# A change to a kernel

A Trainium2 kernel in raw Bass. Each change is traced through the code before it is run; then its result is given, and at the end why.

## The inputs

From the reference program:

~~~python
kernel_name = 'mk_perceiver_d2_seqx_r8_117eb7'
~~~

The reference program's inputs, by name, type and shape:

~~~text
x: float32 [2, 128, 128]
ctx_1024: float32 [2, 2048, 128]
mask_BxS2_ik0: int32 [2, 2048]
L0_xattn_Wq: float32 [128, 128]
L0_xattn_bq: float32 [128]
L0_xattn_Wk: float32 [128, 128]
L0_xattn_bk: float32 [128]
L0_xattn_Wv: float32 [128, 128]
L0_xattn_bv: float32 [128]
L0_xattn_Wo: float32 [128, 128]
L0_xattn_bo: float32 [128]
L0_attn_Wq: float32 [128, 128]
L0_attn_Wk: float32 [128, 128]
L0_attn_Wv: float32 [128, 128]
L0_attn_Wo: float32 [128, 128]
L0_ffn_Wr: float32 [128, 8]
L0_ffn_br: float32 [8]
L0_ffn_W1: float32 [8, 128, 512]
L0_ffn_b1: float32 [8, 512]
L0_ffn_W2: float32 [8, 512, 128]
L0_ffn_b2: float32 [8, 128]
L1_xattn_Wq: float32 [128, 128]
L1_xattn_Wkv: float32 [128, 256]
L1_xattn_Wproj: float32 [128, 128]
L1_xattn_bproj: float32 [128]
L1_attn_W_in: float32 [128, 512]
L1_attn_b_in: float32 [512]
L1_attn_conv_w: float32 [256, 1, 4]
L1_attn_conv_b: float32 [256]
L1_attn_W_bc: float32 [256, 512]
L1_attn_b_bc: float32 [512]
L1_attn_log_decay: float32 [256]
L1_attn_W_out: float32 [256, 128]
L1_attn_b_out: float32 [128]
L1_ffn_w_gate: float32 [512, 128]
L1_ffn_w_up: float32 [512, 128]
L1_ffn_w_down: float32 [128, 512]
~~~

## The kernel

This version passes the check below. Parts that the changes do not touch are left out, as marked.

~~~python
import concourse.bass as bass
from concourse import mybir
from contextlib import ExitStack
import numpy as np
ALU = mybir.AluOpType
ACT = mybir.ActivationFunctionType
AX = mybir.AxisListType
F32 = mybir.dt.float32
BF16 = mybir.dt.bfloat16
I32 = mybir.dt.int32
U32 = mybir.dt.uint32
P = 128
B = 2
H, DH = 16, 8
G = 4
J = H // G
CTX = 2048
NT = CTX // P
NS = 2
E, SLOTS, CAP = 8, 32, 20
HC = 4
# ... lines 22 to 29 stand in the diff
    at, out = 0, {}
    for name, w in widths.items():
        out[name] = (at, at + w)
# ... lines 33 to 42 stand in the diff
SCAN, SCAN_W = columns(win=4 * P, bin=4, cw=8, cb=2, bbc=4, ld=2, wout=2 * P, wbc=8 * P)
FFN, FFN_W = columns(gate=4 * P, up=4 * P, down=4 * P)
def program(nc, d):
    with ExitStack() as ctx:
        def sb(name, shape, dt=F32):
            return ctx.enter_context(nc.sbuf_tensor(name, shape, dt))
        def ps(name, shape, dt=F32):
            return ctx.enter_context(nc.psum_tensor(name, shape, dt))
        made = {}
        def sem(name):
# ... lines 53 to 59 stand in the diff
        first = sb("first", [P, FIRST_W])
# ... lines 61 to 67 stand in the diff
        w2 = sb("w2", [P, E * HC, P])
        cross = sb("cross", [P, CROSS_W])
        scanw = sb("scanw", [P, SCAN_W])
        ffn = sb("ffn", [P, FFN_W])
        mask = sb("mask", [B * NT, P], I32)
        def part(t, table, name):
            a, b = table[name]
            return t[:, a:b]
        def tile(t, b):
            return t[:, b * P:(b + 1) * P]
        ident = part(const, CONST, "ident")
# ... lines 79 to 84 stand in the diff
        neghalf = sb("neghalf", [P, B])
        stats = sb("stats", [P, B, 6])
        mv = sb("mv", [P, B, 2])
        veps = sb("veps", [P, B])
# ... lines 89 to 91 left out
        QT = sb("QT", [P, B, P])
        KT = sb("KT", [P, B * NS, P])
        QB = sb("QB", [P, B, J, P])
        KB = sb("KB", [P, B * NS, J, P])
        rope = sb("rope", [P, 2, 2, P])
        VA = sb("VA", [P, B, H, 32])
        VB = sb("VB", [P, B, H, 32])
        VX = sb("VX", [P, B * NS, H, 32])
        MX = sb("MX", [P, B, NS, G, J])
        R = sb("R", [P, B, G, 32])
        EX = sb("EX", [P, B, J, P])
# ... lines 103 to 108 stand in the diff
        PR = blocks[:, 0:4]
        PT = blocks[:, 4:8]
        keepm = sb("keepm", [B * NT, P])
        act32 = sb("act32", [B * NT, 1])
# ... lines 113 to 177 left out
        wabs = sb("wabs", [P, 3])
        wjunk = sb("wjunk", [P, HC * P])
# ... lines 180 to 197 left out
        sh = sb("sh", [P, B])
        banks = ps("banks", [P, 8, 512])
        S = banks[:, 0:4, :]
        T = banks[:, 4:6, :]
        O = banks[:, 6, :]
        D = banks[:, 7, :]
        def bank(half, g):
            return banks[:, 4 * half + g, :]
        def quarter(t, g):
            return t[32 * g:32 * g + 32]
# ... lines 208 to 210 left out
        def _(e):
            e.dma_start(X[:, :, :], d["x"].rearrange("b t c -> t b c")).then_inc(sem("x_in"), 16)
# ... lines 213 to 215 left out
            e.dma_start(woA[:, :], d["woA"]).then_inc(sem("attn_in"), 16)
            e.dma_start(selfw[:, :], d["selfw"]).then_inc(sem("attn_in"), 16)
            e.dma_start(cross[:, :], d["cross"]).then_inc(sem("attn_in"), 16)
# ... lines 219 to 224 left out
            e.dma_start(scanw[:, :], d["scanw"]).then_inc(sem("late_in"), 16)
            e.dma_start(ffn[:, :], d["ffn"]).then_inc(sem("late_in"), 16)
# ... lines 227 to 243 left out
            for b in range(B):
                e.wait_ge(sem("x_out"), b + 1)
                e.dma_start(d["out"][b], X[:, b, :]).then_inc(sem("stored"), 16)
            e.wait_ge(sem("stored"), 32)
        @block.gpsimd
        def _(e):
            e.memset(neghalf[:, :], -0.5).then_inc(sem("pool_const"), 1)
            e.memset(ones[:, :], 1.0).then_inc(sem("pool_const"), 1)
            e.memset(fours[:, :], 4.0).then_inc(sem("pool_const"), 1)
            e.memset(onesb[:, :], 1.0).then_inc(sem("pool_const"), 1)
# ... lines 254 to 262 stand in the diff
            def power(n):
                for b in range(B):
                    e.wait_ge(sem("veps"), B * n + b + 1)
# ... lines 266 to 280 stand in the diff
            e.tensor_scalar(bbc2[:, :], part(scanw, SCAN, "bbc")[:, 2:4], 2.0, None, ALU.mult).then_inc(sem("scan_const"), 1)
            for k in range(4):
                e.tensor_scalar(taps[:, k, :], ident, part(scanw, SCAN, "cw")[:, 4 + k:5 + k], None, ALU.mult)\
                    .then_inc(sem("scan_const"), 1)
            e.wait_ge(sem("wscale"), 1)
            for m in range(3):
                w = ffn[:, m * HC * P:(m + 1) * HC * P]
# ... lines 288 to 291 left out
                e.tensor_scalar(wtmp[:, :], wtmp[:, :], MAGIC, 1.0, ALU.subtract, ALU.min).then_inc(sem("w_round"), 1)
                e.wait_ge(sem("w_round"), 3 * m + 2)
                e.tensor_scalar(wq3[:, m, :], wtmp[:, :], -1.0, None, ALU.max).then_inc(sem("w_round"), 1)
            e.wait_ge(sem("avec"), 1)
            e.wait_ge(sem("pool_zero"), ZEROED)
            for ct in range(2):
                for b in range(B):
# ... lines 299 to 305 stand in the diff
        def _(e):
            e.dma_start(const[:, :], d["const"]).then_inc(sem("const_in"), 16)
            e.wait_ge(sem("const_in"), 16)
            e.activation(constb[:, :], const[:, 0:CONSTB_W], ACT.Copy).then_inc(sem("constb"), 1)
            def exps(p, u, half, order, bias=0.0):
                for k, g in enumerate(order):
                    e.wait_ge(sem(f"ks{u}"), upto(p, "ks", k + 1, u))
                    e.activation(PX[:, u, g, :], bank(half, g), ACT.Exp, bias=bias).then_inc(sem(f"ex{u}"), 1)
            def heads_out(p, b, source):
                e.wait_ge(sem("pv"), upto(p, "pv", b + 1))
                e.activation(OS[:, b, :], source, ACT.Copy).then_inc(sem("os"), 1)
            def heads_turned(p, b, source):
# ... lines 318 to 329 stand in the diff
            e.wait_ge(sem("A_k"), 1)
            e.activation(KT[:, 0:B, :].rearrange("p b k -> p (b k)"), O[:, 0:B * P], ACT.Identity,
                         bias=part(first, FIRST, "bk")).then_inc(sem("kt"), 1)
            e.wait_ge(sem("pool_zero"), ZEROED)
            for b in range(B):
                e.wait_ge(sem("A_v"), B)
                e.activation(VA[:, b, :, 0:DH], S[:, 1, b * P:(b + 1) * P].rearrange("p (h d) -> p h d", d=DH),
                             ACT.Copy).then_inc(sem("va"), 1)
            for b in range(B):
                xn_transposed(0, b)
            for b in range(B):
                e.wait_ge(sem("A_q"), b + 1)
                e.activation(QT[:, b, :], T[:, b, P:2 * P], ACT.Identity,
                             bias=part(first, FIRST, "bq")).then_inc(sem("qt"), 1)
            attention("A_")
            for b in range(B):
                xn_transposed(1, b)
# ... lines 347 to 359 stand in the diff
            e.activation(lg[:, :, :], lg[:, :, :], ACT.Exp).then_inc(sem("C_exp"), 1)
            e.wait_ge(sem("D_k"), 1)
            e.wait_ge(sem("D_v"), 1)
            e.activation(KT[:, :, :].rearrange("p t k -> p (t k)"), O[:, :], ACT.Copy).then_inc(sem("kt"), 1)
            for s in range(B * NS):
                e.activation(VX[:, s, :, 0:DH], D[:, s * P:(s + 1) * P].rearrange("p (h d) -> p h d", d=DH),
                             ACT.Copy).then_inc(sem("va"), 1)
            e.wait_ge(sem("late_in"), 32)
            e.activation(avec[:, 0:2], part(scanw, SCAN, "ld"), ACT.Exp).then_inc(sem("decay_exp"), 1)
            for b in range(B):
                e.wait_ge(sem("C_buf"), b + 1)
                e.activation(buf[:, :, b, :], T[:, b, 0:E * SLOTS].rearrange("p (e s) -> p e s", e=E),
# ... lines 372 to 383 left out
            for b in range(B):
                e.wait_ge(sem("D_q"), b + 1)
                e.activation(QT[:, b, :], T[:, b, P:2 * P], ACT.Copy).then_inc(sem("qt"), 1)
            many = e.value_load(most[0:1, 0:1], min_val=0, max_val=NT)
            e.wait_ge(sem("D_bias"), 2)
            exps("D_", 0, 0, range(G), biasK[:, 0:1])
            exps("D_", 1, 0, range(G), biasK[:, 1:2])
            heads_out("D_", 0, bank(0, 0))
            exps("D_", 2, 1, range(G), biasK[:, 2:3])
            exps("D_", 3, 0, LAST, biasK[:, 3:4])
# ... lines 394 to 420 left out
            e.wait_ge(sem("E_conv"), 1)
            e.activation(th[:, 0, :], conv[:, :, :].rearrange("p b t -> p (b t)"), ACT.Tanh,
                         scale=0.5).then_inc(sem("E_th"), 1)
            for b in range(B):
                e.wait_ge(sem("F_gate"), 2 * b + 1)
                e.wait_ge(sem("F_ch"), 1)
                e.activation(thf[:, b, :], S[:, 2 * b, :], ACT.Tanh, scale=ch[:, b:b + 1]).then_inc(sem("F_th"), 1)
            e.wait_ge(sem("F_hqt"), 1)
            e.activation(hqT[:, 0, :, :].rearrange("p h t -> p (h t)"),
                         T[:, 0, :].bitcast(BF16)[:, 0:HC * P], ACT.Copy).then_inc(sem("F_hqs"), 1)
        @block.vector
        def _(e):
            count = [0]
            def link(ins):
                count[0] += 1
                ins.then_inc(sem("dve_step"), 1)
                e.wait_ge(sem("dve_step"), count[0])
# ... lines 438 to 441 left out
            def residual(p, b):
                source = S[:, b, 0:P] if p == "C_" else bank(b, 3)[:, 0:P]
# ... lines 444 to 456 left out
            def greatest(p, u, half, out):
                for k in range(2):
                    e.wait_ge(sem(f"qs{u}"), upto(p, "qs", 2 * k + 2, u))
                    last = e.tensor_reduce(out[:, 2 * k:2 * k + 2, :],
                                           banks[:, 4 * half + 2 * k:4 * half + 2 * k + 2, :].rearrange(
                                               "p g (j k) -> p g j k", j=J), AX.X, ALU.max, negate=True)
                    last.then_inc(sem(f"mx{u}"), 1)
            def shifts(p, b, source):
                e.wait_ge(sem("mt"), upto(p, "mt", b + 1))
                e.tensor_tensor(EX[:, b, :, :], source.unsqueeze(1).to_broadcast([P, J, P]),
                                rowed.unsqueeze(2).to_broadcast([P, J, P]), ALU.mult).then_inc(sem("sh"), 1)
            def normalised(p, b, source, scale_by=None):
                e.wait_ge(sem("z"), upto(p, "z", b + 1))
                z = source.rearrange("p (h r) -> p h r", h=H)
                link(e.reciprocal(RSUM[:, b, :], z[:, :, DH]))
                r = RSUM[:, b, :].unsqueeze(2).to_broadcast([P, H, DH])
                if scale_by is None:
                    e.tensor_tensor(att[:, b, :, :], z[:, :, 0:DH], r, ALU.mult).then_inc(sem("att"), 1)
# ... lines 475 to 490 stand in the diff
                    meanwhile()
                normalise(n, 1)
            def first_batch(p):
                residual(p, 0)
                moments(0)
            def both_batches(p, n, factor=None):
                if factor is None:
                    e.wait_ge(sem("out"), upto(p, "out", B))
                    link(e.tensor_tensor(X[:, :, :], X[:, :, :], projected, ALU.add))
# ... lines 500 to 520 left out
            def spread(p, t):
                e.tensor_tensor(KB[:, t, :, :], KT[:, t, :].unsqueeze(1).to_broadcast([P, J, P]),
                                headed.unsqueeze(2).to_broadcast([P, J, P]), ALU.mult).then_inc(sem("kb"), 1)
            def kept_tiles():
# ... lines 525 to 527 left out
                e.tensor_scalar(actv[:, :], part(const, CONST, "tile")[0:B * NT], act32[:, 0:1], None, ALU.mult).then_inc(sem("act"), 1)
                e.tensor_scalar(actb[:, :], part(const, CONST, "batch")[0:B * NT], act32[:, 0:1], None, ALU.mult).then_inc(sem("act"), 1)
# ... lines 530 to 535 left out
            def tile_list():
# ... lines 537 to 543 left out
                link(last)
                link(e.tensor_scalar(idf[:, :, :], lst[:, :, :], 1.0, 1.0, ALU.max, ALU.subtract))
                e.tensor_copy(ids[:, :, :], idf[:, :, :]).then_inc(sem("list_made"), 1)
                link(e.tensor_scalar(have[:, :, :], lst[:, :, 0:NS], 0.0, None, ALU.is_gt))
                link(e.tensor_scalar(anyk[:, :], cnt[:, :], 1.0, None, ALU.min))
                link(e.reciprocal(ranyk[:, :], anyk[:, :]))
                link(e.tensor_tensor(nanf[:, :], ranyk[:, :], anyk[:, :], ALU.mult))
            for b in range(B):
                moments(b)
# ... lines 553 to 563 stand in the diff
                turned = (S[:, 0, :], S[:, 2, :]) if b == 0 else (O, D)
                for k, (source, name, out) in enumerate(zip(turned, ("B_k", "B_q"), (KT[:, b, :], QT[:, b, :]))):
                    e.wait_ge(sem(name), b + 1)
# ... lines 567 to 579 stand in the diff
                link(e.tensor_scalar(wmean[:, :], O[:, 0:3], 1.0 / (HC * P * P), EPS, ALU.mult, ALU.max))
                e.reciprocal(wscale[:, :], wmean[:, :]).then_inc(sem("wscale"), 1)
            def decay_vector():
                e.wait_ge(sem("decay_exp"), 1)
                link(e.tensor_scalar(avec[:, 0:2], avec[:, 0:2], 1.0, None, ALU.add))
                e.reciprocal(avec[:, 2:4], avec[:, 0:2]).then_inc(sem("avec"), 1)
            def keys_of_D():
# ... lines 587 to 594 left out
                e.wait_ge(sem("kt"), upto("D_", "kt", 1))
# ... lines 596 to 612 left out
            ex = part(const, CONST, "expert")
# ... lines 614 to 652 left out
            def general(b):
# ... lines 654 to 658 left out
                with e.Fori(0, NT) as i:
                    with e.If(n > i):
# ... lines 661 to 681 left out
                        for half in range(2):
                            e.wait_ge(sem(f"g_t{b}"), 2 * i + (half + 1))
# ... lines 684 to 700 left out
            def joined(b):
                e.wait_ge(sem(f"mx{NS * b}"), upto("D_", "mx", 2, NS * b))
                e.wait_ge(sem(f"mx{NS * b + 1}"), upto("D_", "mx", 2, NS * b + 1))
                e.tensor_tensor(R[:, b, :, 0:J], MX[:, b, 0, :, :], MX[:, b, 1, :, :], ALU.min).then_inc(sem("D_mj"), 1)
# ... lines 705 to 712 left out
                e.wait_ge(sem("attT"), upto("D_", "attT", B))
# ... lines 714 to 719 left out
            for k in range(3):
                ins = e.scalar_tensor_tensor(conv[:, :, :], upad[:, 0, :, k:k + P], cw[:, k:k + 1], conv[:, :, :],
# ... lines 722 to 724 left out
                else:
                    ins.then_inc(sem("E_conv"), 1)
# ... lines 727 to 757 left out
            def quantise(src, peak, factor, scale, tmp, out, done):
# ... lines 759 to 762 left out
                for b in range(B):
                    e.wait_ge(sem("dve_step"), rounded[b])
                    e.tensor_scalar(out[:, b, :], tmp[:, b, :], MAGIC, 127.0, ALU.subtract, ALU.min).then_inc(sem(done), 1)
# ... lines 766 to 790 left out
            scaled = step(e.tensor_scalar(kd[:, :], kd[:, :], wmean[:, 2:3], None, ALU.mult))
            e.wait_ge(sem("F_hqt"), 2)
            e.tensor_copy(hqT[:, 1, :, :].rearrange("p h t -> p (h t)"),
                          T[:, 1, :].bitcast(BF16)[:, 0:HC * P]).then_inc(sem("F_xqs"), 1)
            e.wait_ge(sem("dve_step"), scaled)
# ... lines 796 to 800 left out
        def _(e):
            def mm(out, lhsT, rhs, start=True, stop=True):
                return e.matmul(out, lhsT, rhs, start=start, stop=stop, skip_group_check=True)
            def norm_t(n, b):
                e.wait_ge(sem("xn"), B * n + b + 1)
                e.transpose(T[:, b, 0:P], xn[:, b, :], ident).then_inc(sem("xn_t"), 1)
            def keep_warm(where, spare=S[:, 3, :]):
                for _ in range(WARM[where]):
                    mm(spare.rearrange("p (j k) -> p j k", j=J), onesb[:, :],
                       onesb[:, :].unsqueeze(1).to_broadcast([P, J, P]))
            def query_scores(p, b, t, half, groups):
                for g in groups:
                    last = e.matmul(bank(half, g), quarter(QT, g)[:, b, :],
                                    quarter(KB, g)[:, t, :, :].rearrange("p j k -> p (j k)"), start=False, stop=True,
                                    tile_position=(32 * g, 0), skip_group_check=True)
                    last.then_inc(sem(f"qs{t}"), 1)
            def key_scores(b, t, half, groups, first):
                for g in groups:
                    e.matmul(bank(half, g), quarter(KT, g)[:, t, :],
                             quarter(QB, g)[:, b, :, :].rearrange("p j k -> p (j k)"), start=first, stop=False,
                             tile_position=(32 * g, 0), skip_group_check=True)
            def subtract(p, b, t, half, groups):
                for g in groups:
                    e.matmul(bank(half, g), quarter(ones, g)[:, :],
                             quarter(EX, g)[:, b, :, :].rearrange("p j k -> p (j k)"), start=False, stop=True,
                             tile_position=(32 * g, 0), skip_group_check=True).then_inc(sem(f"ks{t}"), 1)
            def causal(half, g, name):
                mm(bank(half, g).rearrange("p (j k) -> p j k", j=J), identb,
                   part(constb, CONSTB, name).unsqueeze(1).to_broadcast([P, J, P]), stop=False)
            def values(p, b, out, v, units, groups):
                for g in groups:
                    for t in units:
                        e.wait_ge(sem(f"ex{t}"), upto(p, "ex", (LAST.index(g) if p == "D_" and t == 3 else g) + 1, t))
                    for j in range(J):
                        for t in units:
                            last = e.matmul(out[32 * j:32 * j + 32, g * P:(g + 1) * P], v[:, t, g * J + j, :],
                                            PX[:, t, g, j * P:(j + 1) * P], start=(t == units[0]), stop=(t == units[-1]),
                                            tile_position=(0, 32 * j), skip_group_check=True)
                return last
            def turn_heads(p, b, out):
                e.wait_ge(sem("os"), upto(p, "os", b + 1))
                for g in range(G):
                    last = e.transpose(out[:, g * P:(g + 1) * P], OS[:, b, g * P:(g + 1) * P], ident)
                last.then_inc(sem("z"), 1)
            def turn_back(p, b, out):
                e.wait_ge(sem("att"), upto(p, "att", b + 1))
                e.transpose(out[:, 0:P], att[:, b, :, :].rearrange("p h d -> p (h d)"), ident).then_inc(sem("attT"), 1)
            def project(p, b, wo, brow):
                out = bank(b, 3)[:, 0:P]
                if brow is not None:
                    mm(out, ones[0:1, :], brow, stop=False)
                e.wait_ge(sem("at"), upto(p, "at", b + 1))
# ... lines 853 to 888 stand in the diff
            fctx = part(first, FIRST, "ctx")
            mm(O[:, 0:B * P], part(first, FIRST, "wk"), fctx).then_inc(sem("A_k"), 1)
            e.wait_ge(sem("rows_in"), 16)
            for b in range(B):
                mm(S[:, 1, b * P:(b + 1) * P], tile(fctx, b), part(first, FIRST, "wv"), stop=False)
                mm(S[:, 1, b * P:(b + 1) * P], ones[0:1, :], part(rows, ROWS, "bv"), start=False).then_inc(sem("A_v"), 1)
# ... lines 895 to 897 left out
            keep_warm("A_q", D)
            for b in range(B):
                e.wait_ge(sem("xnT"), b + 1)
                mm(T[:, b, P:2 * P], part(first, FIRST, "wq"), tile(xnT, b)).then_inc(sem("A_q"), 1)
            e.wait_ge(sem("constb"), 1)
            e.wait_ge(sem("act"), 2)
            mm(D[0:1, 0:B * NT], actv[:, :], ident[0:B * NT, 0:B * NT])
# ... lines 905 to 921 stand in the diff
                for out, names, done in zip(outs, (("wk", "wks"), ("wq", "wqs")), ("B_k", "B_q")):
                    for k, w in enumerate(names):
# ... lines 924 to 946 stand in the diff
            last.then_inc(sem("C_logits"), 1)
            e.wait_ge(sem("attn_in"), 48)
            e.wait_ge(sem("ctxS_in"), 16 * B * NS)
            mm(O[:, :], part(cross, CROSS, "wk"), ctxS[:, :, :].rearrange("p s k -> p (s k)")).then_inc(sem("D_k"), 1)
            for t in range(B * NS):
                last = mm(D[:, t * P:(t + 1) * P], ctxS[:, t, :], part(cross, CROSS, "wv"))
            last.then_inc(sem("D_v"), 1)
            e.wait_ge(sem("C_oh"), B)
            mm(S[:, 3, 0:B * E], part(constb, CONSTB, "before"), ohb[:, :, :].rearrange("p b e -> p (b e)"))\
# ... lines 956 to 961 left out
            e.wait_ge(sem("va"), upto("D_", "va", B * NS))
# ... lines 963 to 969 left out
            for i in range(4):
                e.wait_ge(sem(f"w1_in{i}"), 16)
                for k in range(2 * HC):
                    ex, hc = 2 * i + k // HC, k % HC
# ... lines 974 to 981 left out
            e.wait_ge(sem("kt"), upto("D_", "kt", 1))
            e.wait_ge(sem("C_cts"), 1)
            for b in range(B):
                for h in range(2):
# ... lines 986 to 988 left out
                    for hc in range(HC):
                        for j in range(4):
                            ex = 4 * h + j
                            last = e.matmul((O, D)[b][32 * j:32 * j + 32, h * P:(h + 1) * P],
                                            hid[:, ex, hc, b * SLOTS:(b + 1) * SLOTS], w2[:, ex * HC + hc, :],
                                            start=(hc == 0), stop=(hc == HC - 1), tile_position=(0, 32 * j),
                                            skip_group_check=True)
# ... lines 996 to 1005 left out
            for b in range(B):
                e.wait_ge(sem("xnT"), 3 * B + b + 1)
                mm(T[:, b, P:2 * P], part(cross, CROSS, "wq"), tile(xnT, b)).then_inc(sem("D_q"), 1)
            many = e.value_load(most[0:1, 0:1], min_val=0, max_val=NT)
            def general(b):
                n = e.value_load(cnti[0:1, b:b + 1], min_val=0, max_val=NT)
                with e.Fori(0, NT) as i:
                    with e.If(n > i):
# ... lines 1014 to 1016 left out
                        mm(T[:, 0, P:2 * P], gctx[:, :], part(cross, CROSS, "wv")).then_inc(sem(f"g_kv{b}"), 1)
# ... lines 1018 to 1037 left out
                e.transpose(T[:, 1, 0:P], att[:, b, :, :].rearrange("p h d -> p (h d)"), ident).then_inc(sem(f"g_attT{b}"), 1)
                e.wait_ge(sem("g_at"), b + 1)
            def kept_query(b, t, half, groups):
                e.wait_ge(sem("kb"), upto("D_", "kb", t + 1))
                for g in groups:
                    e.matmul(bank(half, g).rearrange("p (j k) -> p j k", j=J), onesb[32 * g:32 * g + 1, :],
                             biasR[32 * g:32 * g + 1, t, :].unsqueeze(1).to_broadcast([1, J, P]), start=True, stop=False,
                             tile_position=(32 * g, 0), skip_group_check=True)
                query_scores("D_", b, t, half, groups)
            e.wait_ge(sem("qt"), upto("D_", "qt", 1))
            kept_query(0, 0, 0, range(G))
            e.wait_ge(sem("qt"), upto("D_", "qt", B))
# ... lines 1050 to 1052 left out
            e.wait_ge(sem("qb"), upto("D_", "qb", B))
            key_scores(0, 0, 0, range(G - 1), True)
            kept_query(1, 2, 1, range(G))
            e.wait_ge(sem("sh"), upto("D_", "sh", 1))
# ... lines 1057 to 1059 left out
            for k, pair in enumerate(((0, 1), (2, 3))):
                e.wait_ge(sem("mx2"), upto("D_", "mx", k + 1, 2))
                kept_query(1, 3, 1, pair)
                e.wait_ge(sem("ex0"), upto("D_", "ex", 2 * k + 2, 0))
                key_scores(0, 1, 0, pair, True)
                subtract("D_", 0, 1, 0, pair)
            e.wait_ge(sem("va"), upto("D_", "va", B * NS))
            values("D_", 0, bank(0, 0), VX, (0, 1), range(G)).then_inc(sem("pv"), 1)
# ... lines 1068 to 1070 left out
            e.wait_ge(sem("sh"), upto("D_", "sh", 2))
# ... lines 1072 to 1076 left out
            e.wait_ge(sem("os"), upto("D_", "os", 1))
            key_scores(1, 3, 0, LAST[3:], True)
            subtract("D_", 1, 3, 0, LAST[3:])
            e.wait_ge(sem("ex2"), upto("D_", "ex", 2, 2))
# ... lines 1081 to 1083 left out
            values("D_", 1, bank(1, 0), VX, (2, 3), LAST[2:]).then_inc(sem("pv"), 1)
            turn_heads("D_", 1, bank(0, 1))
            turn_back("D_", 1, bank(0, 2))
            with e.If(many > NS):
                e.wait_ge(sem("at"), upto("D_", "at", B))
# ... lines 1089 to 1097 left out
            for ct in (1, 0, 2, 3):
                mm(S[:, ct, 0:B * P], tile(win, ct), xnT[:, :]).then_inc(sem("E_u" if ct < 2 else "E_g"), 1)
# ... lines 1100 to 1124 left out
            for kt in range(2):
                e.wait_ge(sem("E_y"), kt + 1)
# ... lines 1127 to 1138 left out
            for b in range(B):
                mm(S[:, 2 * b, :], tile(xqT, b), wq3[:, 0, :]).then_inc(sem("F_gate"), 1)
                mm(S[:, 2 * b + 1, :], tile(xqT, b), wq3[:, 1, :]).then_inc(sem("F_gate"), 1)
# ... lines 1142 to 1151 left out
def constants():
    c = np.zeros((P, CONST_W), np.float32)
    def put(name, value):
        a, b = CONST[name]
        c[:, a:b] = value
    r = np.arange(P)
    put("ident", np.eye(P))
    put("causal", np.where(r[None, :] > r[:, None], NEG, 0.0))
    put("causalT", np.where(r[:, None] > r[None, :], NEG, 0.0))
    put("before", r[:, None] < r[None, :])
    inv = (np.float32(1.0) / np.float32(10000.0) ** (np.arange(0, DH, 2, dtype=np.float32) / np.float32(DH))).astype(np.float32)
    ang = (r.astype(np.float32)[None, :] * inv[(r % DH) % (DH // 2)][:, None]).astype(np.float32)
    put("cos", np.cos(ang))
# ... lines 1165 to 1170 stand in the diff
    put("expert", np.arange(E)[None, :])
    return c
def layout(i):
    def pack(table, width, parts, n=P):
        out = np.zeros((n, width), np.float32)
        for name, v in parts.items():
            a, b = table[name]
            out[:, a:b] = v
# ... lines 1179 to 1184 stand in the diff
    swap = (np.arange(P) // DH) * DH + (np.arange(P) + DH // 2) % DH
    a = {}
    a["x"] = i["x"]
    a["ctxT"] = ctxT
    a["mask"] = i["mask_BxS2_ik0"]
    a["first"] = pack(FIRST, FIRST_W, dict(
# ... lines 1191 to 1200 stand in the diff
    b1 = i["L0_ffn_b1"].reshape(E, HC, P).transpose(2, 0, 1).reshape(P, E * HC)
    b2 = np.repeat(i["L0_ffn_b2"].reshape(2, 4, P).transpose(1, 0, 2), 32, axis=0).reshape(P, 2 * P)
    a["moe"] = pack(MOE, MOE_W, dict(wr=i["L0_ffn_Wr"], b1=b1, b2=b2))
    a["w1"] = i["L0_ffn_W1"].transpose(1, 0, 2)
    a["w2"] = i["L0_ffn_W2"].reshape(E * HC, P, P).transpose(1, 0, 2)
    a["cross"] = pack(CROSS, CROSS_W, dict(wq=i["L1_xattn_Wq"], wk=i["L1_xattn_Wkv"][:, 0:P],
                                           wv=i["L1_xattn_Wkv"][:, P:2 * P], wo=i["L1_xattn_Wproj"]))
    a["scanw"] = pack(SCAN, SCAN_W, dict(
# ... lines 1209 to 1225 left out
~~~

## The check

Each version is built for the chip and then run in the instruction-level simulator with its race detector on. The run must end, and the outputs must be finite and agree with the reference within bounds. A version can fail by a data race, a semaphore race, a deadlock, NaN or inf, wrong values, a read of memory that it has not written, or a refusal by the build. The simulator fills memory that was never written with NaN and refuses most reads of bytes that still belong to an earlier tile.

## Change 1, to the kernel above

~~~diff
--- before.py
+++ after.py
@@ -22,8 +22,8 @@
 EPS = 1e-5
 SCALE = DH ** -0.5
 NEG = -1e30
-WARM = dict(start=17, A_q=4, A_norm=8, B_norm=8, C_norm=9, D_norm=8, E_conv=4, E_gate=2, E_norm=12)
-ZEROED = 11
+WARM = dict(start=17, A_q=4, A_norm=3, B_norm=4, C_norm=9, D_norm=8, E_conv=4, E_gate=2, E_norm=12)
+ZEROED = 9
 MAGIC = 1.5 * 2 ** 23
 LAST = (1, 2, 3, 0)
 def columns(**widths):
@@ -33,10 +33,10 @@
         at += w
     return out, at
 FIRST, FIRST_W = columns(wq=P, wk=P, wv=P, bq=1, bk=1, ctx=B * P)
-CONST, CONST_W = columns(ident=P, causal=P, causalT=P, before=P, cos=P, sin=P, scaled=J, row=J, slot=SLOTS, tile=1,
+CONST, CONST_W = columns(ident=P, causal=P, causalT=P, before=P, cos=P, sin=P, scaled=J, row=J, row16=J * G, slot=SLOTS, tile=1,
                          batch=B, expert=E)
 CONSTB, CONSTB_W = columns(ident=P, causal=P, causalT=P, before=P)
-SELF, SELF_W = columns(wq=P, wqs=P, wk=P, wks=P, wv=P, wo=P)
+SELF, SELF_W = columns(wq=P, wqs=P, wk=P, wks=P, wv=P, wo=G * P)
 ROWS, ROWS_W = columns(bv=P, bo=P, br=E, bproj=P, bout=P, cb=P)
 MOE, MOE_W = columns(wr=E, b1=E * HC, b2=2 * P)
 CROSS, CROSS_W = columns(wq=P, wk=P, wv=P, wo=P)
@@ -53,7 +53,9 @@
             if name not in made:
                 made[name] = ctx.enter_context(nc.semaphore(name))
             return made[name]
-        EACH = dict(kt=(0, 1, 3), kb=(0, 2, 4), va=(0, 2, 4), qs=(0, 4, 8), ks=(0, 4, 8), ex=(0, 4, 8))
+        EACH = dict(kt=(0, 1, 3), kb=(0, 0, 0), mj=(0, 0, 0), os=(0, 0, 0), z=(0, 0, 0), att=(0, 0, 0), attT=(0, 0, 0),
+                    at=(0, 0, 0), mq=(0, 2, 4), pv=(0, 4, 8), sum=(0, 4, 8), on=(0, 4, 8), qs=(0, 4, 8), ks=(0, 4, 8),
+                    ex=(0, 4, 8))
         def upto(p, name, n, unit=0):
             return n if unit >= B else EACH.get(name, (0, 2, 4))["ABD".index(p[0])] + n
         X = sb("X", [P, B, P])
@@ -61,7 +63,7 @@
         const = sb("const", [P, CONST_W])
         constb = sb("constb", [P, CONSTB_W], BF16)
         selfw = sb("selfw", [P, SELF_W])
-        woA = sb("woA", [P, P])
+        woA = sb("woA", [P, G * P])
         rows = sb("rows", [1, ROWS_W])
         moe = sb("moe", [P, MOE_W])
         w1 = sb("w1", [P, E, HC * P])
@@ -79,6 +81,7 @@
         identb = part(constb, CONSTB, "ident")
         headed = part(const, CONST, "scaled")
         rowed = part(const, CONST, "row")
+        rowed16 = part(const, CONST, "row16")
         ones = sb("ones", [P, P])
         fours = sb("fours", [1, P])
         onesb = sb("onesb", [P, P], BF16)
@@ -103,6 +106,8 @@
         PX = sb("PX", [P, B * NS, G, J * P])
         OS = sb("OS", [P, B, G * P])
         RSUM = sb("RSUM", [P, B, H])
+        MQ = sb("MQ", [P, B, 32])
+        RC = KB[:, 0:B, :, :].rearrange("p b j k -> p b (j k)")
         att = sb("att", [P, B, H, DH])
         AT = sb("AT", [P, B, P])
         blocks = PX[:, :, :, :].rearrange("p u g n -> p (u g n)").rearrange("p (a j k) -> p a j k", j=NS * J, k=P)
@@ -254,9 +259,8 @@
             for t in (VA, VB, VX, R, upad, decay, gV, gbias):
                 n = len(t.shape)
                 e.memset(t[tuple([slice(None)] * n)], 0.0).then_inc(sem("pool_zero"), 1)
-            for k, t in enumerate((VA, VB, VX)):
-                e.wait_ge(sem("pool_zero"), 3)
-                e.memset(t[:, :, :, DH:DH + 1], 1.0).then_inc(sem("pool_zero"), 1)
+            e.wait_ge(sem("pool_zero"), 3)
+            e.memset(VX[:, :, :, DH:DH + 1], 1.0).then_inc(sem("pool_zero"), 1)
             def power_both(n):
                 e.wait_ge(sem("veps"), B * (n + 1))
                 e.tensor_tensor(rstd[:, :], veps[:, :], neghalf[:, :], ALU.pow).then_inc(sem("rstd"), B)
@@ -266,15 +270,15 @@
                     e.tensor_tensor(rstd[:, b:b + 1], veps[:, b:b + 1], neghalf[:, 0:1], ALU.pow).then_inc(sem("rstd"), 1)
             e.wait_ge(sem("pool_const"), 4)
             e.wait_ge(sem("const_in"), 16)
-            def spread_queries(p):
-                for b in range(B):
+            def spread_queries(p, batches):
+                for b in batches:
                     e.wait_ge(sem("qt"), upto(p, "qt", b + 1))
                     e.tensor_tensor(QB[:, b, :, :], QT[:, b, :].unsqueeze(1).to_broadcast([P, J, P]),
                                     headed.unsqueeze(2).to_broadcast([P, J, P]), ALU.mult).then_inc(sem("qb"), 1)
             power(0)
-            spread_queries("A_")
+            spread_queries("A_", (1,))
             power(1)
-            spread_queries("B_")
+            spread_queries("B_", (1,))
             power(2)
             e.wait_ge(sem("late_in"), 32)
             e.tensor_scalar(bgh[:, :], part(scanw, SCAN, "bin")[:, 2:4], 0.5, None, ALU.mult).then_inc(sem("scan_const"), 1)
@@ -299,7 +303,7 @@
                     e.tensor_copy(decay[:, ct, b, 1:P],
                                   avec[:, 2 + ct:3 + ct].to_broadcast([P, P - 1])).then_inc(sem("decay"), 1)
             power(3)
-            spread_queries("D_")
+            spread_queries("D_", range(B))
             power_both(4)
             power_both(5)
         @block.scalar
@@ -318,12 +322,8 @@
                 e.wait_ge(sem("attT"), upto(p, "attT", b + 1))
                 e.activation(AT[:, b, :], source, ACT.Copy).then_inc(sem("at"), 1)
             def attention(p):
-                exps(p, 0, 0, range(G))
-                heads_out(p, 0, bank(0, 0))
-                exps(p, 1, 1, range(G))
-                heads_turned(p, 0, bank(0, 2)[:, 0:P])
-                heads_out(p, 1, bank(1, 0))
-                heads_turned(p, 1, bank(1, 2)[:, 0:P])
+                for b in range(B):
+                    exps(p, b, b, range(G))
             def xn_transposed(n, b):
                 e.wait_ge(sem("xn_t"), B * n + b + 1)
                 e.activation(tile(xnT, b), T[:, b, 0:P], ACT.Copy).then_inc(sem("xnT"), 1)
@@ -347,13 +347,15 @@
                 e.wait_ge(sem("B_v"), b + 1)
                 e.activation(VB[:, b, :, 0:DH], T[:, b, P:2 * P].rearrange("p (h d) -> p h d", d=DH),
                              ACT.Copy).then_inc(sem("va"), 1)
+            def weight_sums():
+                e.wait_ge(sem("late_in"), 32)
+                for m in range(3):
+                    if m:
+                        e.wait_ge(sem("wabs"), m)
+                    e.activation(wjunk[:, :], ffn[:, m * HC * P:(m + 1) * HC * P], ACT.Abs,
+                                 accum_out=wabs[:, m:m + 1]).then_inc(sem("wabs"), 1)
+            weight_sums()
             attention("B_")
-            e.wait_ge(sem("late_in"), 32)
-            for m in range(3):
-                if m:
-                    e.wait_ge(sem("wabs"), m)
-                e.activation(wjunk[:, :], ffn[:, m * HC * P:(m + 1) * HC * P], ACT.Abs,
-                             accum_out=wabs[:, m:m + 1]).then_inc(sem("wabs"), 1)
             for b in range(B):
                 xn_transposed(2, b)
             e.wait_ge(sem("C_lg"), 1)
@@ -475,16 +477,43 @@
                 else:
                     e.scalar_tensor_tensor(att[:, b, :, :], z[:, :, 0:DH], scale_by[:, b:b + 1], r, ALU.mult,
                                            ALU.mult).then_inc(sem("att"), 1)
+            def spread_first(p):
+                e.wait_ge(sem("qt"), upto(p, "qt", 1))
+                e.tensor_tensor(QB[:, 0, :, :], QT[:, 0, :].unsqueeze(1).to_broadcast([P, J, P]),
+                                headed.unsqueeze(2).to_broadcast([P, J, P]), ALU.mult).then_inc(sem("qb"), 1)
+            def greatest_of_keys(p, b):
+                for k in range(2):
+                    e.wait_ge(sem(f"qs{b}"), upto(p, "qs", 2 * k + 2, b))
+                    e.tensor_reduce(R[:, b, 2 * k:2 * k + 2, 0:J * G],
+                                    banks[:, 4 * b + 2 * k:4 * b + 2 * k + 2, :].rearrange("p g (c i) -> p g c i", i=32),
+                                    AX.X, ALU.max, negate=True, apply_transpose=True).then_inc(sem(f"mx{b}"), 1)
+            def shifts_of_keys(p, b, source):
+                e.wait_ge(sem("mt"), upto(p, "mt", b + 1))
+                e.tensor_reduce(MQ[:, b, :], source.rearrange("p (k i) -> p i k", k=G), AX.X, ALU.min)\
+                    .then_inc(sem("mq"), 1)
+                e.wait_ge(sem("mq"), upto(p, "mq", b + 1))
+                e.tensor_tensor(EX[:, b, :, :].rearrange("p j (c i) -> p (j c) i", i=32),
+                                MQ[:, b, :].unsqueeze(1).to_broadcast([P, J * G, 32]),
+                                rowed16.unsqueeze(2).to_broadcast([P, J * G, 32]), ALU.mult).then_inc(sem("sh"), 1)
+            def divided(p, b, k):
+                half = slice(2 * k * P, 2 * (k + 1) * P)
+                e.wait_ge(sem("sum"), upto(p, "sum", 2 * b + k + 1, 0))
+                link(e.reciprocal(RC[:, b, half], bank(b, 2)[:, half]))
+                e.wait_ge(sem("pv"), upto(p, "pv", 2 * b + k + 1))
+                e.tensor_tensor(OS[:, b, half], bank(b, 1)[:, half], RC[:, b, half], ALU.mult).then_inc(sem("on"), 1)
             def attention(p, n, between=None, meanwhile=None):
-                for b in range(B):
-                    greatest(p, b, b, R[:, b, :, 0:J])
-                    shifts(p, b, bank(b, 3)[:, 0:P])
+                greatest_of_keys(p, 0)
+                shifts_of_keys(p, 0, bank(1, 3)[:, 0:P])
+                greatest_of_keys(p, 1)
+                shifts_of_keys(p, 1, bank(0, 0)[:, 0:P])
+                divided(p, 0, 0)
                 if between:
                     between()
-                normalised(p, 0, bank(0, 1))
+                divided(p, 0, 1)
                 first_batch(p)
                 normalise(n, 0)
-                normalised(p, 1, bank(1, 1))
+                for k in range(2):
+                    divided(p, 1, k)
                 residual(p, 1)
                 moments(1)
                 if meanwhile:
@@ -553,11 +582,9 @@
             kept_tiles()
             for b in range(B):
                 normalise(0, b)
-            e.wait_ge(sem("kt"), upto("A_", "kt", 1))
-            for b in range(B):
-                spread("A_", b)
             kept_counts()
             e.wait_ge(sem("pool_zero"), ZEROED)
+            spread_first("A_")
             attention("A_", 1, between=tile_list)
             cs = const[:, CONST["cos"][0]:CONST["sin"][1]].rearrange("p (k t) -> p k t", k=2)
             def rotate(b):
@@ -567,13 +594,9 @@
                     link(e.tensor_tensor(rope[:, k, :, :], source[:, 0:2 * P].rearrange("p (k t) -> p k t", k=2), cs,
                                          ALU.mult))
                     last = e.tensor_tensor(out, rope[:, k, 0, :], rope[:, k, 1, :], ALU.add)
-                    if k == 0:
-                        last.then_inc(sem("kt"), 1)
-                        e.wait_ge(sem("kt"), upto("B_", "kt", b + 1))
-                        spread("B_", b)
-                    else:
-                        last.then_inc(sem("qt"), 1)
+                    last.then_inc(sem("kt" if k == 0 else "qt"), 1)
             rotate(0)
+            spread_first("B_")
             rotate(1)
             def weight_scales():
                 e.wait_ge(sem("F_wsum"), 1)
@@ -853,36 +876,59 @@
                 mm(out, AT[:, b, :], wo, start=(brow is None)).then_inc(sem("out"), 1)
             def greatest_turned(p, b, out):
                 e.transpose(out[:, 0:P], R[:, b, :, :].rearrange("p g r -> p (g r)"), ident).then_inc(sem("mt"), 1)
+            def scores(p, b, groups):
+                for g in groups:
+                    e.matmul(bank(b, g), quarter(KT, g)[:, b, :], quarter(QB, g)[:, b, :, :].rearrange("p j k -> p (j k)"),
+                             start=False, stop=False, tile_position=(32 * g, 0), skip_group_check=True)\
+                        .then_inc(sem(f"qs{b}"), 1)
+            def weigh(p, b, v, half):
+                for g in (2 * half, 2 * half + 1):
+                    e.wait_ge(sem(f"ex{b}"), upto(p, "ex", max(g + 1, 3), b))
+                    for j in range(J):
+                        last = e.matmul(bank(b, 2)[32 * j:32 * j + 32, g * P:(g + 1) * P], ones[:, 0:32],
+                                        PX[:, b, g, j * P:(j + 1) * P], start=True, stop=True, tile_position=(0, 32 * j),
+                                        skip_group_check=True)
+                    if g % 2:
+                        last.then_inc(sem("sum"), 1)
+                    for j in range(J):
+                        last = e.matmul(bank(b, 1)[32 * j:32 * j + 32, g * P:(g + 1) * P], v[:, b, g * J + j, :],
+                                        PX[:, b, g, j * P:(j + 1) * P], start=True, stop=True, tile_position=(0, 32 * j),
+                                        skip_group_check=True)
+                last.then_inc(sem("pv"), 1)
+            def project_heads(p, b, wo, brow):
+                out = bank(b, 3)[:, 0:P]
+                if brow is not None:
+                    mm(out, ones[0:1, :], brow, stop=False)
+                for g in range(G):
+                    if g % 2 == 0:
+                        e.wait_ge(sem("on"), upto(p, "on", 2 * b + g // 2 + 1))
+                    last = mm(out, OS[:, b, g * P:(g + 1) * P], wo[:, g * P:(g + 1) * P], start=(g == 0 and brow is None),
+                              stop=(g == G - 1))
+                last.then_inc(sem("out"), 1)
             def attention(p, v, wo, brow):
-                def keys(b):
-                    e.wait_ge(sem(f"mx{b}"), upto(p, "mx", 2, b))
-                    greatest_turned(p, b, bank(b, 3))
-                    for g in range(G - 1):
-                        causal(b, g, "causalT")
-                    e.wait_ge(sem("qb"), upto(p, "qb", b + 1))
-                    key_scores(b, b, b, range(G - 1), False)
-                    e.wait_ge(sem("sh"), upto(p, "sh", b + 1))
-                    subtract(p, b, b, b, range(G - 1))
-                    causal(b, G - 1, "causalT")
-                    key_scores(b, b, b, (G - 1,), False)
-                    subtract(p, b, b, b, (G - 1,))
-                for b in range(B):
-                    e.wait_ge(sem("qt"), upto(p, "qt", b + 1))
-                    e.wait_ge(sem("kb"), upto(p, "kb", b + 1))
-                    query_scores(p, b, b, b, range(G))
-                keys(0)
+                e.wait_ge(sem("qb"), upto(p, "qb", 1))
+                scores(p, 0, range(G))
+                e.wait_ge(sem("qb"), upto(p, "qb", 2))
+                scores(p, 1, range(G - 1))
+                e.wait_ge(sem("mx0"), upto(p, "mx", 2, 0))
+                greatest_turned(p, 0, bank(1, 3))
+                e.wait_ge(sem("mq"), upto(p, "mq", 1))
+                causal(1, G - 1, "causalT")
+                scores(p, 1, (G - 1,))
+                e.wait_ge(sem("sh"), upto(p, "sh", 1))
+                subtract(p, 0, 0, 0, range(G))
+                e.wait_ge(sem("mx1"), upto(p, "mx", 2, 1))
+                e.wait_ge(sem("ex0"), upto(p, "ex", 1, 0))
+                greatest_turned(p, 1, bank(0, 0))
                 e.wait_ge(sem("va"), upto(p, "va", B))
-                values(p, 0, bank(0, 0), v, (0,), range(G)).then_inc(sem("pv"), 1)
-                keys(1)
-                turn_heads(p, 0, bank(0, 1))
-                values(p, 1, bank(1, 0), v, (1,), range(2))
-                turn_back(p, 0, bank(0, 2))
-                values(p, 1, bank(1, 0), v, (1,), (2,))
-                project(p, 0, wo, brow)
-                values(p, 1, bank(1, 0), v, (1,), (3,)).then_inc(sem("pv"), 1)
-                turn_heads(p, 1, bank(1, 1))
-                turn_back(p, 1, bank(1, 2))
-                project(p, 1, wo, brow)
+                weigh(p, 0, v, 0)
+                e.wait_ge(sem("sh"), upto(p, "sh", 2))
+                subtract(p, 1, 1, 1, range(G))
+                weigh(p, 0, v, 1)
+                project_heads(p, 0, wo, brow)
+                for half in range(2):
+                    weigh(p, 1, v, half)
+                project_heads(p, 1, wo, brow)
             e.wait_ge(sem("pool_const"), 4)
             keep_warm("start")
             e.wait_ge(sem("first_in"), 16)
@@ -905,17 +951,15 @@
             mm(D[:, B * NT:B * NT + B], ones[0:B * NT, :], actb[:, :]).then_inc(sem("act_t"), 1)
             e.wait_ge(sem("va"), upto("A_", "va", B))
             for g in range(G):
-                causal(0, g, "causal")
+                causal(0, g, "causalT")
             e.wait_ge(sem("qt"), upto("A_", "qt", B))
             e.wait_ge(sem("kt"), upto("A_", "kt", 1))
+            for g in range(G - 1):
+                causal(1, g, "causalT")
             e.wait_ge(sem("listed"), 1)
-            for g in range(G):
-                causal(1, g, "causal")
             e.wait_ge(sem("attn_in"), 48)
             attention("A_", VA, woA[:, :], part(rows, ROWS, "bo"))
-            keep_warm("A_norm", S[:, 1, :])
-            e.wait_ge(sem("attn_in"), 48)
-            for b in range(B):
+            def projections_of_B(b):
                 norm_t(1, b)
                 e.wait_ge(sem("xnT"), B + b + 1)
                 outs = (S[:, 0, :], S[:, 2, :]) if b == 0 else (O, D)
@@ -924,23 +968,29 @@
                         last = mm(out[:, k * P:(k + 1) * P], part(selfw, SELF, w), tile(xnT, b))
                     last.then_inc(sem(done), 1)
                 mm(T[:, b, P:2 * P], tile(xnT, b), part(selfw, SELF, "wv")).then_inc(sem("B_v"), 1)
+            projections_of_B(0)
+            keep_warm("A_norm", S[:, 1, :])
+            projections_of_B(1)
             for g in (1, 3):
-                causal(0, g, "causal")
+                causal(0, g, "causalT")
             e.wait_ge(sem("kt"), upto("B_", "kt", 1))
-            causal(0, 0, "causal")
+            causal(0, 0, "causalT")
             e.wait_ge(sem("qt"), upto("B_", "qt", 1))
-            causal(0, 2, "causal")
+            causal(0, 2, "causalT")
             e.wait_ge(sem("va"), upto("B_", "va", B))
-            e.wait_ge(sem("qt"), upto("B_", "qt", B))
-            for g in range(G):
-                causal(1, g, "causal")
+            for g in range(2):
+                causal(1, g, "causalT")
+            e.wait_ge(sem("kt"), upto("B_", "kt", 2))
+            causal(1, 2, "causalT")
+            e.wait_ge(sem("qt"), upto("B_", "qt", 2))
             attention("B_", VB, part(selfw, SELF, "wo"), None)
             e.wait_ge(sem("wabs"), 3)
-            mm(O[:, 0:3], ones[:, :], wabs[:, :]).then_inc(sem("F_wsum"), 1)
-            keep_warm("B_norm", S[:, 1, :])
             e.wait_ge(sem("moe_in"), 16)
             for b in range(B):
                 norm_t(2, b)
+                if b == 0:
+                    mm(O[:, 0:3], ones[:, :], wabs[:, :]).then_inc(sem("F_wsum"), 1)
+                    keep_warm("B_norm", S[:, 1, :])
                 e.wait_ge(sem("xnT"), 2 * B + b + 1)
                 mm(S[:, 2, b * E:(b + 1) * E], tile(xnT, b), part(moe, MOE, "wr"), stop=False)
                 last = mm(S[:, 2, b * E:(b + 1) * E], ones[0:1, :], part(rows, ROWS, "br"), start=False)
@@ -1165,6 +1215,7 @@
     put("sin", np.where((r % DH < DH // 2)[:, None], -np.sin(ang), np.sin(ang)))
     put("scaled", SCALE * (r[:, None] // DH % J == np.arange(J)[None, :]))
     put("row", r[:, None] % 32 == np.arange(J)[None, :])
+    put("row16", r[:, None] % 32 == np.arange(J * G)[None, :])
     put("slot", np.where(np.arange(SLOTS) < CAP, np.arange(SLOTS), -1)[None, :])
     put("tile", (r % NT + 1)[:, None])
     put("batch", (r[:, None] // NT == np.arange(B)[None, :]))
@@ -1179,6 +1230,10 @@
         return out
     def tiles(w, n):
         return w.reshape(n, P, -1).transpose(1, 0, 2).reshape(P, -1)
+    def heads(w):
+        out = np.zeros((J, 32, G, P), np.float32)
+        out[:, 0:DH] = w.reshape(G, J, DH, P).transpose(1, 2, 0, 3)
+        return out.reshape(P, G * P)
     def cols(v, n):
         return v.reshape(n, P).T
     ctxT = np.ascontiguousarray(i["ctx_1024"].transpose(2, 0, 1))
@@ -1191,10 +1246,10 @@
         wq=i["L0_xattn_Wq"].T, wk=i["L0_xattn_Wk"].T, wv=i["L0_xattn_Wv"].T, bq=i["L0_xattn_bq"][:, None],
         bk=i["L0_xattn_bk"][:, None], ctx=ctxT[:, :, 0:P].reshape(P, B * P)))
     a["const"] = constants()
-    a["woA"] = i["L0_xattn_Wo"].T
+    a["woA"] = heads(i["L0_xattn_Wo"].T)
     wqT, wkT = i["L0_attn_Wq"].T, i["L0_attn_Wk"].T
     a["selfw"] = pack(SELF, SELF_W, dict(wq=wqT, wqs=wqT[:, swap], wk=wkT, wks=wkT[:, swap], wv=i["L0_attn_Wv"].T,
-                                         wo=i["L0_attn_Wo"].T))
+                                         wo=heads(i["L0_attn_Wo"].T)))
     a["rows"] = pack(ROWS, ROWS_W, dict(bv=i["L0_xattn_bv"], bo=i["L0_xattn_bo"], br=i["L0_ffn_br"],
                                         bproj=i["L1_xattn_bproj"], bout=i["L1_attn_b_out"],
                                         cb=i["L1_attn_conv_b"][P:2 * P]), 1)
~~~

### Trace

1. Hunks, in order.
   - WARM counts fall; `ZEROED` goes 11 to 9.
   - CONST gains `row16`; SELF's `wo` and `woA` widen to G*P.
   - EACH bases change: `kb`, `mj`, `os`, `z`, `att`, `attT`, `at` have base 0; `mq`, `pv`, `sum`, `on` are added.
   - `MQ` is new; `RC` aliases `KB[:, 0:B]`.
   - Pool sets ones only in VX. `spread_queries` takes `batches`, (1,) for A and B.
   - ScalarE attention is only `exps`; `weight_sums` moves ahead of attention B.
   - VectorE gains `spread_first`, `greatest_of_keys`, `shifts_of_keys` and `divided`; the key spreads of A and B go.
   - TensorE gains `scores`, `weigh` and `project_heads`, with a new attention order; masks become `causalT`; the projections of B are split by batch; the `F_wsum` matmul moves.
   - Host: `row16`, and `heads` for both output weights.

2. ZEROED. Eight tensors are in `for t in (VA, VB, VX, R, upad, decay, gV, gbias)`, each adding 1, and one VX memset adds 1. The total is 9, which matches. VA and VB now hold zeros in columns 8 to 31, and the sums come from `ones[:, 0:32]` matmuls instead. This closes.

3. Do the EACH bases match the counts? `weigh` runs twice per batch, so `sum` and `pv` gain 4 per phase. `divided` adds 4 to `on` per phase. `mq` gains 2 per phase. `os`, `z`, `att`, `attT` and `at` have no increment left in A or B, so D starts at 0. `scores` adds 4 to `qs{b}` per phase, `subtract` adds 4 to `ks{b}`, `exps` adds 4 to `ex{b}`, and `greatest_of_keys` adds 2 to `mx{b}`. All agree with the table. `qb` stays at the default (0, 2, 4) and still gains 2 per phase, now from two engines; step 7 takes this up.

4. The maximum. For each 32x32 block the transposed reduce gives, at partition 32q+i and column c, the negated maximum over that quadrant's keys. Columns 16 to 31 of R stay zero from the Pool memset, which VectorE awaits through `ZEROED`. After the TensorE transpose, rows are (g, c) and columns are (quadrant, i). `rearrange("p (k i) -> p i k", k=G)` with a minimum leaves one shift per query, and `row16` selects block c from row 32g+c. `subtract` adds it through ones over 32 rows. The values are consistent. In D, stale columns 4 to 15 of R meet zeros in `row`, so finite leftovers vanish.

5. PSUM banks.
   - `greatest_turned(p, 0, bank(1, 3))` writes bank 7. In B, `rotate(1)` has read D, and TensorE has waited for `qt` of batch 1. `causal(1, G - 1, ...)` follows the wait on `mq`, by which VectorE has read the bank.
   - `greatest_turned(p, 1, bank(0, 0))` follows `ex0` at 1, so ScalarE has finished bank 0.
   - `weigh` uses banks 1 and 2 of the half after `max(g + 1, 3)` exps, so both have been read.
   - `project_heads` writes bank 3 after the second `weigh`, which waited for the fourth exp.
   - `F_wsum` goes to O, which is `bank(1, 2)`; `project_heads` for batch 1 has already waited for `on` of both halves, so its divisors were read.
   These close.

6. RC over KB. In A and B nothing else uses KB, since both `spread` calls are gone. VectorE writes and reads RC with a `link` between, and D's `spread` comes behind later `link` waits on the same engine, which cover those reads. `heads` places feature d of head (g, j) at row 32j+d, column block g, matching OS, and its other rows are zero. This closes.

7. Who increments `qb`, and can TensorE tell the two apart? In phase A there are two producers:
   - Pool: `spread_queries("A_", (1,))` waits `qt` at 2, writes `QB[:, 1]`, then `.then_inc(sem("qb"), 1)`.
   - VectorE: `spread_first("A_")` waits `qt` at 1, writes `QB[:, 0]`, then `.then_inc(sem("qb"), 1)`.
   TensorE runs `e.wait_ge(sem("qb"), upto(p, "qb", 1))`, a wait for 1, and then `scores(p, 0, range(G))`, which reads `QB[:, 0]`. Before the change Pool made both increments in batch order, so 1 meant batch 0.

8. Does anything order Pool's increment after VectorE's? Pool's wait is on `qt` at 2, supplied by ScalarE's two activations, which follow `A_q` from TensorE. None of these follows `spread_first`. VectorE reaches `spread_first` only after `normalise(0, b)`, `kept_counts()` and `wait_ge(sem("pool_zero"), ZEROED)`. TensorE feeds the tile counts through `act_t` after its `A_q` matmuls, so Pool may well start first. The reverse order is not enforced either. The Trainium skill (the architecture overview) says engines run in parallel and synchronise only through semaphores.

9. Do TensorE's other waits cover VectorE's write? Before `attention("A_", ...)` it waits `va`, `qt`, `kt`, `listed` and `attn_in`. `qt`, `kt` and `va` come from ScalarE here, and `attn_in` from DMA. The increment of `listed` is in left-out lines. As it guards bank 7, its natural place is the tile counting ahead of `spread_first`, but that line is unseen. No printed line orders `QB[:, 0]` before the read.

10. Phase B: `spread_first("B_")` is issued on VectorE between `rotate(0)` and `rotate(1)`, and Pool waits for `qt` upto 2, which `rotate(1)` increments afterwards on VectorE's queue. Batch 0 therefore precedes batch 1 there. The wait for `qb` at 2 in A needs both increments and is sound. Only the first wait of phase A is ambiguous.

11. Moved `weight_sums`: ScalarE waits `late_in` at 32, which DMA supplies without depending on attention B. `F_wsum` follows `wabs` at 3. No cycle appears.

12. The certain fault is phase A's `qb` wait for 1: two engines increment the semaphore with no order between them, and either increment meets it. That holds whichever finishes first. If Pool finishes first, `QB[:, 0]` is also read before or during VectorE's write, so a data race or an unwritten read is the second possibility. The forecast is a semaphore race on `qb`.

Verdict before the run: it fails with a semaphore race (chance of passing: 6 in 100).

### Result

The version failed with a semaphore race.

~~~text
SemaphoreRace: PE (I-1187) waits for semaphore $129 qb >= 1, which can be met by DVE (I-587) (incremented it to 1) and also by Pool (I-262) (incremented it to 2): on hardware the wait may pass after either.
~~~

## Trying a fix

Steps 7, 8 and 12 found this. PE (I-1187) is the `qb` >= 1 wait before `scores(p, 0, range(G))`; DVE (I-587) is `spread_first`, Pool (I-262) is `spread_queries`. A separate count per producer identifies the batch without making Pool wait for VectorE.

~~~diff
--- before.py
+++ after.py
@@ -56,5 +56,5 @@
         EACH = dict(kt=(0, 1, 3), kb=(0, 0, 0), mj=(0, 0, 0), os=(0, 0, 0), z=(0, 0, 0), att=(0, 0, 0), attT=(0, 0, 0),
                     at=(0, 0, 0), mq=(0, 2, 4), pv=(0, 4, 8), sum=(0, 4, 8), on=(0, 4, 8), qs=(0, 4, 8), ks=(0, 4, 8),
-                    ex=(0, 4, 8))
+                    ex=(0, 4, 8), qb=(0, 1, 2), qf=(0, 1, 2))
         def upto(p, name, n, unit=0):
             return n if unit >= B else EACH.get(name, (0, 2, 4))["ABD".index(p[0])] + n
@@ -481,5 +481,5 @@
                 e.wait_ge(sem("qt"), upto(p, "qt", 1))
                 e.tensor_tensor(QB[:, 0, :, :], QT[:, 0, :].unsqueeze(1).to_broadcast([P, J, P]),
-                                headed.unsqueeze(2).to_broadcast([P, J, P]), ALU.mult).then_inc(sem("qb"), 1)
+                                headed.unsqueeze(2).to_broadcast([P, J, P]), ALU.mult).then_inc(sem("qf"), 1)
             def greatest_of_keys(p, b):
                 for k in range(2):
@@ -907,7 +907,7 @@
                 last.then_inc(sem("out"), 1)
             def attention(p, v, wo, brow):
+                e.wait_ge(sem("qf"), upto(p, "qf", 1))
+                scores(p, 0, range(G))
                 e.wait_ge(sem("qb"), upto(p, "qb", 1))
-                scores(p, 0, range(G))
-                e.wait_ge(sem("qb"), upto(p, "qb", 2))
                 scores(p, 1, range(G - 1))
                 e.wait_ge(sem("mx0"), upto(p, "mx", 2, 0))
~~~

VectorE alone raises `qf`, to 1 in A and 2 in B; Pool alone raises `qb`, to 1, 2 and, after D, 4. Each wait of TensorE then names one producer, and `upto("D_", "qb", B)` now gives 4. New risks are one more semaphore and a left-out line that counts `qb` by a literal number. A second fault hidden by the first remains possible, but the printed bank and count checks show none. Chance of passing: 84 in 100.

The patched version failed with a data race.

~~~text
PsumBankConflict: PSUM bank conflict (core 0): DVE READ(banks) and the earlier PE WRITE(banks) both use PSUM bank 2, partitions 0-31, and nothing orders them: the earlier instruction is PE instruction #75 and engine DVE is only synchronized with PE instructions through #66. Two engines may not access one 2048-byte PSUM bank within the same 32-partition quadrant at the same time, reads included and whether or not their bytes overlap (here partitions 0-31 on PE and 0-127 on DVE): the bank is one single-ported RAM per partition and the hardware does not arbitrate. On trn2 the NEFF runs to completion and NRT reports TRAINIUM_NC_ERROR_TYPE_PSUM_COLLISION (NRT_EXEC_COMPLETED_WITH_ERR, code 1004), a colliding read can return corrupted data and a colliding Activation or DVE write is mostly dropped; measured for every pairing of a PE write, an Activation read or write and a DVE read or write in one block, clean across quadrants and across banks. Order the two with a semaphore wait, or put them on different banks. (neuron-cc's scheduler fences such pairs, in a pass concourse does not run; Tile
~~~

### A second try, on top of the first

The semaphore race is gone, and a PSUM fault that it hid now shows. DVE reads all 128 partitions of bank 2 while PE #75 writes partitions 0-31; DVE is synchronised only through PE #66. The message is cut after "Tile". The numbers fit `divided(p, 0, 0)`: its `sum` wait covers the last `g` = 1 sum as #66, then come four value matmuls, four of `subtract`, and #75, the first sum of `weigh(p, 0, v, 1)`. The two halves differ in columns but share the bank. The change's `weigh` and `divided` lack a wait backwards; `bank(b, 1)` and batch 1 have the same gap. The second half must await `on` of the first, which follows both reads. One wait in `weigh` mends all four places.

~~~diff
--- before.py
+++ after.py
@@ -883,4 +883,6 @@
                         .then_inc(sem(f"qs{b}"), 1)
             def weigh(p, b, v, half):
+                if half:
+                    e.wait_ge(sem("on"), upto(p, "on", 2 * b + 1))
                 for g in (2 * half, 2 * half + 1):
                     e.wait_ge(sem(f"ex{b}"), upto(p, "ex", max(g + 1, 3), b))
~~~

`on` at `2 * b + 1` follows the reciprocal of bank 2 and the product from bank 1, in either batch. It cannot deadlock: `divided(p, b, 0)` needs only `sum` and `pv` of the first half, and batch 1's earlier residual needs only the first projection. Within a half, sums and values use different banks. Counts stay unchanged. What remains is another collision, or a wrong value in lines left out. Chance of passing: 83 in 100.

The patched version passed the check.

The pass confirms both patches together; the patched version was not run on a chip. They cure both faults. The `on` wait gives up overlap: TensorE's second half of a batch no longer starts beside VectorE's division of the first. In the first forecast, "the printed bank and count checks show none" was false, as run two showed. In the second, "batch 1's earlier residual" is batch 0's, `residual(p, 0)`, in `first_batch`. Before `divided(p, 1, 0)` VectorE also runs `divided(p, 0, 1)`, `tile_list` in phase A, `moments(0)` and `normalise(n, 0)`. Parts of these and of `residual` are left out, so the argument against a deadlock rested partly on lines not shown; the run that passed shows that none occurred.

## Why change 1 failed

The first message gives the rule: a wait that either of two unordered increments can meet fails. Before the change Pool made both increments in batch order, so a count named a batch.

The second message gives the other rule: two engines may not access one PSUM bank within one quadrant with nothing ordering them, even at different columns. The earlier attention raised `pv` once per batch, after all its groups, so `heads_out` read a finished bank.

A chip could be harmed by the first fault: the Trainium skill's architecture overview says engines synchronise only through semaphores, so with Pool first TensorE could read `QB[:, 0]` too early (not run). The left-out increment of `listed` could hardly prevent this: VectorE's printed attention issues none between `spread_first` and waits that need TensorE's scores. By the Trainium skill's PSUM page the second can corrupt the read when the accesses coincide.

The trace in hindsight. The forecast was right, by the right cause: steps 7 and 8 decided it, and the result settles the pair of producers.

Step 5 is false in "These close": for `weigh` it checks only that the exps have read banks 1 and 2. It misses that `divided(p, 0, 0)` starts at `sum` 1 and reads columns 0 to 255 of `bank(0, 2)`, while `weigh(p, 0, v, 1)` writes columns 256 to 511 with no wait on `on`. The second run refused this. `bank(0, 1)` and batch 1 have the same overlap. The patched version orders all of these by the wait on `on`.

Step 9 guessed at the left-out `listed`.

To carry over. When work that fed one counting semaphore is split between two engines, check for each wait that every increment it does not count is ordered after the wait or after the increments it counts. When column halves of a PSUM bank, in the same quadrants, are pipelined between two engines, check that the reader of one half is ordered against the writer of the other.
